# A change to a kernel

A Trainium2 kernel in Tile for eight cores. Each change is traced through the code before it is run; then its result is given, and at the end why.

## The inputs

From the reference program:

~~~python
kernel_name = 'mk_adaln_d1_jaxref_r8_ba7110'
~~~

The reference program's inputs, by name, type and shape, before any split over the cores:

~~~text
L0_attn_x: bfloat16 [1, 2048, 128]
L0_attn_w_qkv: bfloat16 [128, 16, 192]
L0_attn_w_out: bfloat16 [16, 64, 128]
L0_ffn_Wr: bfloat16 [8, 128]
L0_ffn_br: bfloat16 [8]
L0_ffn_W1: bfloat16 [8, 512, 128]
L0_ffn_b1: bfloat16 [8, 512]
L0_ffn_W2: bfloat16 [8, 128, 512]
L0_ffn_b2: bfloat16 [8, 128]
L0_c: bfloat16 [1, 128]
L0_wmod: bfloat16 [128, 768]
~~~

## The kernel

This version passes the check below. Parts that the changes do not touch are left out, as marked.

~~~python
import concourse.bass as bass
import concourse.tile as tile
from concourse import mybir
F32 = mybir.dt.float32
BF = mybir.dt.bfloat16
ALU = mybir.AluOpType
ACT = mybir.ActivationFunctionType
AX = mybir.AxisListType
ET = mybir.EngineType
GROUPS = [list(range(8))]
# ... lines 11 to 17 stand in the diff
    return {
        "L0_ffn_W1": (SHARD8, None, None),
        "L0_ffn_W2": (SHARD8, None, None),
    }
def kernel(tc, ins, outs):
    nc = tc.nc
    x = ins["L0_attn_x"]
    wqkv = ins["L0_attn_w_qkv"]
    wout = ins["L0_attn_w_out"]
    Wr, br = ins["L0_ffn_Wr"], ins["L0_ffn_br"]
    W1, b1, W2, b2 = ins["L0_ffn_W1"], ins["L0_ffn_b1"], ins["L0_ffn_W2"], ins["L0_ffn_b2"]
    c_in, wmod = ins["L0_c"], ins["L0_wmod"]
    out = outs[0]
    NP = len(PIECES)
    with (
        tc.sbuf_pool(name="const", bufs=1) as cp,
        tc.sbuf_pool(name="work", bufs=2) as wp,
# ... lines 35 to 41 stand in the diff
        hall1 = cp.tile([128, 8, 64], BF, name="hall1")
        hall2 = cp.tile([128, 8, 128], BF, name="hall2")
        wall = cp.tile([128, 8, WC], BF, name="wall")
        orecv = [cp.tile([128, 8, n // 8], BF, name=f"orecv{i}") for i, (_, n) in enumerate(PIECES)]
        yrecv = [cp.tile([n // 8, 8, 128], BF, name=f"yrecv{i}") for i, (_, n) in enumerate(PIECES)]
        xs0 = cp.tile([128, 4, 128], BF, name="xs0")
        xo1 = cp.tile([64, 128], BF, name="xo1")
        xo2 = cp.tile([128, 128], BF, name="xo2")
# ... lines 50 to 63 stand in the diff
        nc.sync.dma_start(out=w2n[:], in_=W2[0])
        b1o = cp.tile([128, 4], BF, name="b1o")
        b2o = cp.tile([128, 1], BF, name="b2o")
        with nc.allow_non_contiguous_dma(reason="one small bias vector, loaded once"):
            nc.sync.dma_start(out=b1o[:], in_=b1[bass.ds(pid_sp, 1), :].rearrange("o (c p) -> p (o c)", p=128))
            nc.sync.dma_start(out=b2o[:], in_=b2[bass.ds(pid_sp, 1), :].rearrange("o p -> p o"))
        wo = cp.tile([128, 8, 128], BF, name="wo")
        nc.sync.dma_start(out=wo[:], in_=wout.rearrange("(r h) d e -> (h d) r e", h=2))
        b1z = cp.tile([128, 128], BF, name="b1z")
        nc.sync.dma_start(out=b1z[0:32, :], in_=b1.rearrange("e (c p) -> (e c) p", p=128))
# ... lines 74 to 76 left out
        nc.sync.dma_start(out=brn[:], in_=br[:].unsqueeze(0))
# ... lines 78 to 80 left out
        for i, (t0, n) in enumerate(PIECES):
# ... lines 82 to 86 left out
        epsc = cp.tile([128, 1], F32, name="epsc")
# ... lines 88 to 94 left out
        identf = cp.tile([128, 128], F32, name="identf")
        nc.gpsimd.affine_select(out=identf[:], in_=onesf[:], compare_op=ALU.is_equal, fill=0.0,
                                base=0, pattern=[[1, 128]], channel_multiplier=-1)
        ident = cp.tile([128, 128], BF, name="ident")
        nc.gpsimd.tensor_copy(ident[:], identf[:])
        wq = cp.tile([128, 3, 2, 64], BF, name="wq")
        mod = cp.tile([128, 6], F32, name="mod")
        sc1 = cp.tile([128, 2], F32, name="sc1")
        gate = cp.tile([128, 2], F32, name="gate")
        sg = cp.tile([128, 1], F32, name="sg")
        sil = cp.tile([128, 1], F32, name="sil")
        sil2 = cp.tile([128, 2], BF, name="sil2")
        def warm(k, cols=512):
            w = psS.tile([128, 2, 512], F32, name="warm", tag="S")
            for j in range(k):
                nc.tensor.matmul(w[:, j % 2, 0:cols], lhsT=zer[:, 0:128], rhs=zer[:, 0:cols], start=True, stop=True)
        def gates():
            gmag = cp.tile([128, 2], F32, name="gmag")
            gsgn = cp.tile([128, 2], F32, name="gsgn")
            nc.vector.scalar_tensor_tensor(out=gmag[:], in0=mod[:, 2::3], scalar=-1.0, in1=mod[:, 2::3],
                                           op0=ALU.mult, op1=ALU.max)
            nc.vector.tensor_scalar(gsgn[:], mod[:, 2::3], 0.0, 2.0, op0=ALU.is_ge, op1=ALU.mult)
            nc.vector.tensor_scalar_max(gmag[:], gmag[:], 0.25)
            nc.vector.scalar_tensor_tensor(out=gate[:], in0=gsgn[:], scalar=-1.0, in1=gmag[:],
                                           op0=ALU.add, op1=ALU.mult)
# ... lines 120 to 126 stand in the diff
            if c == 1:
                return hall1[:], [hall1[:, 2 * t:2 * t + 2, :].rearrange("e r p -> e (r p)") for t in range(4)]
            r0 = 4 * (c - 2)
            return hall2[:, r0:r0 + 4, :], [hall2[:, r0 + t, :] for t in range(4)]
        def evac(eng, o, i):
            if eng == "a":
                nc.scalar.copy(o, i)
            else:
                nc.vector.tensor_copy(o, i)
        def kq_mm(c, w):
            ps = psM.tile([128, 512], F32, name="psqk", tag="m")
            nc.tensor.matmul(ps[:], lhsT=wq[:, w, :, :].rearrange("e h d -> e (h d)"), rhs=hsrc(c)[0], start=True, stop=True)
            return ps
        def v_mm(c):
            psv = psM.tile([128, 4, 2, 64], F32, name="psv", tag="m")
            for t in range(4):
                nc.tensor.matmul(psv[:, t, :, :].rearrange("p h d -> p (h d)"), lhsT=hsrc(c)[1][t],
                                 rhs=wq[:, 2, :, :].rearrange("e h d -> e (h d)"), start=True, stop=True)
            return psv
        def kqv(c, engs="vvv"):
            cs = slice(c * 512, (c + 1) * 512)
            ps = kq_mm(c, 1)
            yield
            evac(engs[0], kT[:, cs], ps[:])
            ps = kq_mm(c, 0)
            yield
            evac(engs[1], qT[:, cs], ps[:])
            ps = v_mm(c)
            yield
            evac(engs[2], v[:, c * 4:(c + 1) * 4, :, 0:64], ps[:])
        wown = cp.tile([128, WC], BF, name="wown")
        w2g = cp.tile([128, 512], BF, name="w2g")
        nb1T = cp.tile([128, 32], F32, name="nb1T")
        wrT = cp.tile([128, 8], F32, name="wrT")
# ... lines 161 to 164 left out
        cz = cp.tile([128, 128], BF, name="cz")
# ... lines 166 to 174 left out
        def weights(cc):
# ... lines 176 to 195 left out
            inc = cc.remote_dma_broadcast_einops(wall[:], wown[:], remote_sem=cc.sems[0], repeat="R p f -> S p R f")
            cc.wait_inc(cc.sems[0], inc, acquire=[wall[:]])
        def tables():
# ... lines 199 to 212 left out
            nc.tensor.transpose(psb[:, 32:40], wrn[:], ident[0:8, 0:8])
            yield
            nc.gpsimd.tensor_tensor(out=b2z[0:8, :], in0=b2n[:], in1=gB[0:8, 1, :], op=ALU.mult)
            nc.gpsimd.tensor_tensor(out=wog[:], in0=wo[:], in1=gB[:, 0, :].unsqueeze(1).to_broadcast([128, 8, 128]),
                                    op=ALU.mult)
            nc.vector.tensor_scalar_mul(nb1T[:], psb[:, 0:32], -1.0)
            nc.vector.tensor_copy(wrT[:], psb[:, 32:40])
            brf = cp.tile([1, 8], F32, name="brf")
            nc.vector.tensor_copy(brf[:], brn[:])
            yield
            psr = psM.tile([128, 8], F32, name="psbr", tag="m")
            nc.tensor.matmul(psr[:], lhsT=onesf[0:1, :], rhs=brf[:], start=True, stop=True)
            yield
            nc.vector.tensor_copy(brB[:], psr[:])
        def constants_T():
            pst = psM.tile([8, 128], BF, name="pscz", tag="m")
            nc.tensor.transpose(pst[:], wall[:, :, 1024], ident[:])
            yield
            nc.vector.tensor_copy(cz[0:8, :], pst[:])
# ... lines 232 to 248 stand in the diff
            us = chunk_units(q0, n)
            for ui, (u, used) in enumerate(us):
                steps.append((ci, u, used, ui == 0, ui == len(us) - 1))
        S, P, ACC = {}, {}, {}
        def qk(i):
            ci, u, used, _, _ = steps[i]
            s = psS.tile([128, 2, 512], F32, name="s", tag="S")
            for (j, so, t0, w) in u:
# ... lines 257 to 271 stand in the diff
            P[i] = p
        def pv(i):
# ... lines 274 to 299 stand in the diff
            nc.vector.tensor_copy(oT[:, q0:q0 + n], pst[:, 0:nt, :].rearrange("p t q -> p (t q)"))
        def a2a(cc, i):
            t0, n = PIECES[i]
            inc = cc.remote_dma_broadcast_einops(
                orecv[i][:], oT[:, t0:t0 + n].rearrange("p (s f) -> p s f", s=8),
                remote_sem=cc.sems[1 + 2 * i], rearrange="R p S f -> S p R f")
            cc.wait_inc(cc.sems[1 + 2 * i], inc, acquire=[orecv[i][:]])
        def result(cc, i, y):
            m = PIECES[i][1] // 8
            inc = cc.remote_dma_broadcast_einops(yrecv[i][:], y[0:m, :], remote_sem=cc.sems[2 + 2 * i],
                                                 repeat="R p e -> S p R e")
            cc.wait_inc(cc.sems[2 + 2 * i], inc, acquire=[yrecv[i][:]])
        def store(i):
            t0, n = PIECES[i]
            return nc.sync.dma_start(out=out[0, t0:t0 + n, :].rearrange("(r p) e -> p r e", r=8), in_=yrecv[i][:])
        def outproj(i, psx, rs_):
            m = PIECES[i][1] // 8
            for r in rs_:
                nc.tensor.matmul(psx[0:m, :], lhsT=orecv[i][:, r, :], rhs=wog[:, r, :], start=(r == 0), stop=(r == 7))
        def ln2_stats(i, psx, tail):
            m = PIECES[i][1] // 8
            x2 = wp.tile([128, 128], F32, name="x2", tag="x2")
            nc.vector.tensor_add(x2[0:m, :], psx[0:m, :], xown[i][:])
            st = wp.tile([128, 6], F32, name="st2", tag="st2")
            mv = wp.tile([128, 2], F32, name="mv2", tag="mv2")
            rs = wp.tile([128, 1], F32, name="rs2", tag="rs2")
            nc.vector.bn_stats(st[0:m, :], x2[0:m, :])
            nc.vector.bn_aggr(mv[0:m, :], st[0:m, :])
            if tail:
                nc.scalar.activation(rs[0:m, :], mv[0:m, 1:2], ACT.Ln, bias=epsc[0:m, :])
                nc.scalar.activation(rs[0:m, :], rs[0:m, :], ACT.Exp, scale=-0.5)
            else:
                vr = wp.tile([128, 1], F32, name="vr2", tag="vr2")
                nc.gpsimd.tensor_scalar_add(vr[0:m, :], mv[0:m, 1:2], EPS)
                nc.gpsimd.tensor_tensor(out=rs[0:m, :], in0=vr[0:m, :], in1=mhalf[0:m, 0:1], op=ALU.pow)
            return x2, mv, rs
        def ln2_norm(m, x2, mv, rs):
# ... lines 337 to 358 stand in the diff
            outproj(i, psx, range(8))
            yield
            x2, mv, rs = ln2_stats(i, psx, False)
            yield
            yield
            xn = ln2_norm(m, x2, mv, rs)
            yield
            pst = psM.tile([128, 128], F32, name="pst2", tag="m")
            nc.tensor.transpose(pst[:, 0:m], xn[0:m, :], identf[0:m, 0:m])
# ... lines 368 to 478 stand in the diff
        with tc.collective(replica_groups=GROUPS,
                           shared_outs=[hall1[:], hall2[:], wall[:]] + [t[:] for t in orecv] + [t[:] for t in yrecv],
                           sems=3 + 2 * NP) as cc:
            warm(8)
            nc.scalar.activation(sg[:], cT[:], ACT.Exp, scale=-1.0)
# ... lines 484 to 566 stand in the diff
                    return True
                except StopIteration:
                    finished.add(id(g))
                    if g in side:
                        side.remove(g)
                    return False
            def after(i, g):
                plan.append((i, g))
            for i in range(N):
                ex(i)
# ... lines 577 to 583 stand in the diff
                    pv(i - 1)
                    if steps[i - 1][4]:
                        ci = steps[i - 1][0]
# ... lines 587 to 595 stand in the diff
                for g in list(side):
# ... lines 597 to 607 stand in the diff
~~~

## The check

Each version is built for the chip and then run in the instruction-level simulator with its race detector on. The run must end, and the outputs must be finite and agree with the reference within bounds. A version can fail by a data race, a semaphore race, a deadlock, NaN or inf, wrong values, a read of memory that it has not written, or a refusal by the build. The simulator fills memory that was never written with NaN and refuses most reads of bytes that still belong to an earlier tile. Tile gives a tile its slot at its first write; tiles of one tag take their slots in the order in which the code first writes them, while other ready work may be reordered; a deadlock over slots is found when the kernel is built. The race detector takes semaphore waits and drains, with what follows from them, as order. Queue order serves between TensorE's matmuls and transposes, except in the row-tile case below; on another engine it does not order a compute instruction's write after an earlier compute instruction's read, whatever the distance. It also counts as data races, when nothing orders them, two engines on one PSUM bank and 32-partition quadrant, reads included; two matmuls from different row tiles of one tiling mode into one bank and quadrant; and two Pool instructions in which different Q7 cores both read or both write the same 16 partitions, the cores being counted from each operand's start partition. A wait on an engine's compute instruction covers its earlier compute instructions. Most reads of SBUF or PSUM bytes last written under another tensor's name are refused, padding included.

## Change 1, to the kernel above

~~~diff
--- before.py
+++ after.py
@@ -11,7 +11,7 @@
 SHARD8 = ("core_a", "core_b", "hbm")
 T = 2048
 EPS = 1e-5
-QCHUNKS = [(0, 512), (512, 512), (1024, 512), (1536, 256), (1792, 256)]
+QCHUNKS = [(0, 384), (384, 384), (768, 256), (1024, 256), (1280, 256), (1536, 256), (1792, 256)]
 PIECES = [(0, 1024), (1024, 512), (1536, 512)]
 WC = 1032
 def input_shard_spec():
@@ -35,7 +35,7 @@
         tc.sbuf_pool(name="probs", bufs=4) as pp,
         tc.psum_pool(name="psS", bufs=2) as psS,
         tc.psum_pool(name="psO", bufs=1) as psO,
-        tc.psum_pool(name="psM", bufs=2) as psM,
+        tc.psum_pool(name="psM", bufs=3) as psM,
         tc.manual_schedule(engines={ET.PE, ET.DVE, ET.Activation, ET.Pool, ET.SP}),
     ):
         nc.scalar.preload_act_table_set("natural_log_exp_and_others")
@@ -50,14 +50,13 @@
         cT = cp.tile([128, 1], BF, name="cT")
         wm = cp.tile([128, 768], BF, name="wm")
         wqn = cp.tile([128, 2, 3, 64], BF, name="wqn")
-        nc.sync.dma_start(out=xs0[:], in_=x[0, 0:512, :].rearrange("(p t) e -> p t e", t=4))
+        nc.scalar.dma_start(out=xs0[:], in_=x[0, 0:512, :].rearrange("(p t) e -> p t e", t=4))
         nc.scalar.dma_start(out=cT[:], in_=c_in.rearrange("o p -> p o"))
-        pid_act = nc.scalar.partition_id()
-        nc.scalar.dma_start(out=wqn[:].rearrange("e h s d -> e h (s d)"), in_=wqkv[:, bass.ds(pid_act * 2, 2), :])
+        nc.scalar.dma_start(out=wm[:], in_=wmod[:, :])
         pid_sp = nc.sync.partition_id()
+        nc.sync.dma_start(out=xo1[:], in_=x[0, bass.ds(pid_sp * 64 + 512, 64), :])
+        nc.sync.dma_start(out=wqn[:].rearrange("e h s d -> e h (s d)"), in_=wqkv[:, bass.ds(pid_sp * 2, 2), :])
         nc.sync.dma_start(out=xo2[:], in_=x[0, bass.ds(pid_sp * 128 + 1024, 128), :])
-        nc.sync.dma_start(out=xo1[:], in_=x[0, bass.ds(pid_sp * 64 + 512, 64), :])
-        nc.sync.dma_start(out=wm[:], in_=wmod[:, :])
         w1n = cp.tile([128, 4, 128], BF, name="w1n")
         nc.sync.dma_start(out=w1n[:], in_=W1[0].rearrange("(c p) d -> p c d", p=128))
         w2n = cp.tile([128, 512], BF, name="w2n")
@@ -120,7 +119,8 @@
         qT = cp.tile([128, T], BF, name="qT")
         kT = cp.tile([128, T], BF, name="kT")
         h0 = cp.tile([128, 512], BF, name="h0")
-        hown = cp.tile([128, 192], BF, name="hown")
+        hown1 = cp.tile([128, 64], BF, name="hown1")
+        hown2 = cp.tile([128, 128], BF, name="hown2")
         def hsrc(c):
             if c == 0:
                 return h0[:], [h0[:, t * 128:(t + 1) * 128] for t in range(4)]
@@ -232,17 +232,19 @@
         rinv = cp.tile([128, 16, 2], F32, name="rinv")
         oT = cp.tile([128, T], BF, name="oT")
         def chunk_units(q0, n):
-            kd = q0 // 128
-            segs = [(kd + i, i, n - 128 * i) for i in range(n // 128)] + [(j, 0, n) for j in range(kd)]
-            units = []
-            while segs:
-                u, used = [], 0
-                for sg_ in list(segs):
-                    if used + sg_[2] <= 512:
-                        u.append((sg_[0], used, sg_[1], sg_[2]))
-                        used += sg_[2]
-                        segs.remove(sg_)
-                units.append((u, used))
+            kd, nt = q0 // 128, n // 128
+            segs = [(kd + i, i, nt - i) for i in range(nt)] + [(j, 0, nt) for j in range(kd)]
+            units, u, used = [], [], 0
+            for (j, t0, w) in segs:
+                while w:
+                    k = min(w, 4 - used)
+                    u.append((j, used * 128, t0, k))
+                    used, t0, w = used + k, t0 + k, w - k
+                    if used == 4:
+                        units.append((u, 512))
+                        u, used = [], 0
+            if u:
+                units.append((u, used * 128))
             return units
         steps = []
         for ci, (q0, n) in enumerate(QCHUNKS):
@@ -257,15 +259,15 @@
                 for h in range(2):
                     hs = slice(h * 64, h * 64 + 64)
                     q0 = QCHUNKS[ci][0] + t0 * 128
-                    nc.tensor.matmul(s[:, h, so:so + w], lhsT=kT[hs, j * 128:(j + 1) * 128],
-                                     rhs=qT[hs, q0:q0 + w], start=True, stop=True)
+                    nc.tensor.matmul(s[:, h, so:so + w * 128], lhsT=kT[hs, j * 128:(j + 1) * 128],
+                                     rhs=qT[hs, q0:q0 + w * 128], start=True, stop=True)
             S[i] = s
         def ex(i):
             ci, u, used, _, _ = steps[i]
             p = pp.tile([128, 2, 512], BF, name="p", tag="p")
             nc.scalar.activation(p[:, :, 0:used], S[i][:, :, 0:used], ACT.Exp, scale=0.125)
             for (j, so, t0, w) in u:
-                if j >= QCHUNKS[ci][0] // 128:
+                if j == QCHUNKS[ci][0] // 128 + t0:
                     nc.gpsimd.affine_select(out=p[:, :, so:so + 128], in_=p[:, :, so:so + 128],
                                             compare_op=ALU.is_ge, fill=0.0, base=0,
                                             pattern=[[0, 2], [1, 128]], channel_multiplier=-1)
@@ -274,26 +276,24 @@
             ci, u, used, fst, lst = steps[i]
             nt = QCHUNKS[ci][1] // 128
             if fst:
-                ACC[ci] = [psO.tile([128, 4, 65], F32, name=f"acc{h}", tag=f"acc{h}") for h in range(2)]
+                ACC[ci] = psO.tile([128, 3, 2, 65], F32, name="acc", tag="acc")
             acc = ACC[ci]
-            mms = [(j, so + (t - t0) * 128, t, h) for (j, so, t0, w) in u for t in range(t0, nt) for h in range(2)]
+            mms = [(j, so + (t - t0) * 128, t, h) for (j, so, t0, w) in u for t in range(t0, t0 + w) for h in range(2)]
             for k, (j, o, t, h) in enumerate(mms):
-                nc.tensor.matmul(acc[h][:, t, :], lhsT=P[i][:, h, o:o + 128], rhs=v[:, j, h, :],
-                                 start=fst and k < 2, stop=lst and k >= len(mms) - 2, skip_group_check=True)
+                nc.tensor.matmul(acc[:, t, h, :], lhsT=P[i][:, h, o:o + 128], rhs=v[:, j, h, :],
+                                 start=fst and k == 0, stop=lst and k == len(mms) - 1, skip_group_check=True)
         def normalise(ci):
             q0, n = QCHUNKS[ci]
             nt, k0 = n // 128, q0 // 128
-            on = wp.tile([128, 4, 2, 64], BF, name="on", tag="on")
-            for h in range(2):
-                nc.vector.reciprocal(rinv[:, k0:k0 + nt, h], ACC[ci][h][:, 0:nt, 64])
-            for h in range(2):
-                nc.vector.tensor_tensor(out=on[:, 0:nt, h, :], in0=ACC[ci][h][:, 0:nt, 0:64],
-                                        in1=rinv[:, k0:k0 + nt, h].unsqueeze(2).to_broadcast([128, nt, 64]), op=ALU.mult)
+            on = wp.tile([128, 3, 2, 64], BF, name="on", tag="on")
+            nc.vector.reciprocal(rinv[:, k0:k0 + nt, :], ACC[ci][:, 0:nt, :, 64])
+            nc.vector.tensor_tensor(out=on[:, 0:nt], in0=ACC[ci][:, 0:nt, :, 0:64],
+                                    in1=rinv[:, k0:k0 + nt, :].unsqueeze(3).to_broadcast([128, nt, 2, 64]), op=ALU.mult)
             return on
         def out_T(ci, on):
             q0, n = QCHUNKS[ci]
             nt = n // 128
-            pst = psM.tile([128, 4, 128], BF, name="psto", tag="m")
+            pst = psM.tile([128, 3, 128], BF, name="psto", tag="m")
             for t in range(nt):
                 nc.tensor.transpose(pst[:, t, :], on[:, t, :, :].rearrange("p h d -> p (h d)"), ident[:])
             yield
@@ -337,22 +337,24 @@
             xn = wp.tile([128, 128], F32, name="xn2", tag="xn2")
             nc.vector.tensor_scalar(xn[0:m, :], x2[0:m, :], mv[0:m, 0:1], rs[0:m, 0:1], op0=ALU.subtract, op1=ALU.mult)
             return xn
-        def route(m, psl):
+        def route(m, psl, st):
             lg = wp.tile([128, 8], F32, name="lg", tag="lg")
             nc.vector.tensor_add(lg[0:m, :], psl[0:m, :], brB[0:m, :])
             mx = wp.tile([128, 2], F32, name="mx", tag="mx")
             nc.vector.reduce_max(mx[0:m, 0:1], lg[0:m, :], axis=AX.X)
+            yield
             sc = wp.tile([128, 8], F32, name="sc", tag="sc")
             nc.vector.scalar_tensor_tensor(out=sc[0:m, :], in0=lg[0:m, :], scalar=mx[0:m, 0:1], in1=desc8[0:m, :],
                                            op0=ALU.is_ge, op1=ALU.mult)
             nc.vector.reduce_max(mx[0:m, 1:2], sc[0:m, :], axis=AX.X)
+            yield
             oh = wp.tile([128, 8], F32, name="oh", tag="oh")
             nc.vector.tensor_scalar(oh[0:m, :], sc[0:m, :], mx[0:m, 1:2], None, op0=ALU.is_equal)
-            return oh
-        def piece(cc, i):
+            st["oh"] = oh
+        def front(cc, i, st):
             m = PIECES[i][1] // 8
-            G = 128 // m
             a2a(cc, i)
+            yield
             yield
             yield
             psx = psM.tile([128, 128], F32, name="psx", tag="m")
@@ -368,111 +370,93 @@
             yield
             h2f = wp.tile([128, 128], F32, name="h2f", tag="h2f")
             nc.vector.tensor_scalar(h2f[:, 0:m], pst[:, 0:m], sc1[:, 1:2], mod[:, 3:4], op0=ALU.mult, op1=ALU.add)
-            h2 = wp.tile([128, 128], BF, name="h2", tag="h2")
-            nc.gpsimd.tensor_copy(h2[:, 0:m], h2f[:, 0:m])
-            yield
-            def zmm(g):
-                zt = psM.tile([128, G * 4, m], F32, name="psz", tag="m")
-                for j in range(G * 4):
-                    e, k = g * G + j // 4, j % 4
-                    nc.tensor.matmul(zt[:, j, :], lhsT=wall[:, e, k * 128:(k + 1) * 128], rhs=h2[:, 0:m],
-                                     start=True, stop=True)
-                return zt
+            h2 = cp.tile([128, m], BF, name=f"h2_{i}")
+            nc.gpsimd.tensor_copy(h2[:], h2f[:, 0:m])
+            yield
             psl = psM.tile([128, 8], F32, name="psl", tag="m")
             nc.tensor.matmul(psl[0:m, :], lhsT=h2f[:, 0:m], rhs=wrT[:], start=True, stop=True)
+            st.update(x2=x2, h2=h2, m=m)
+            yield
+            for _ in route(m, psl, st):
+                yield
+        def piece(cc, i):
+            st = {}
+            yield from front(cc, i, st)
+            m, h2, oh, prev = st["m"], st["h2"], st["oh"], st["x2"]
+            def zmm(e):
+                zt = psM.tile([128, 4, m], F32, name="psz", tag="m")
+                for k in range(4):
+                    nc.tensor.matmul(zt[:, k, :], lhsT=wall[:, e, k * 128:(k + 1) * 128], rhs=h2[:], start=True, stop=True)
+                return zt
             z = zmm(0)
             yield
-            oh = route(m, psl)
-            prev = x2
-            NG = 8 // G
             hz, y = {}, {}
-            for g in range(NG + 2):
-                if g >= 2:
-                    for j in range(G):
-                        e = (g - 2) * G + j
-                        ya = wp.tile([128, 128], F32 if e < 7 else BF, name="ya", tag="ya" if e < 7 else "yo")
-                        nc.vector.scalar_tensor_tensor(out=ya[0:m, :], in0=y[g - 2][0:m, j, :], scalar=oh[0:m, e:e + 1],
-                                                       in1=prev[0:m, :], op0=ALU.mult, op1=ALU.add)
-                        prev = ya
-                if g < NG:
-                    hz[g] = wp.tile([128, G * 4, m], BF, name="hz", tag="hz")
-                    nc.vector.tensor_tensor(out=hz[g][:], in0=z[:], in1=nb1T[:, g * G * 4:(g + 1) * G * 4].unsqueeze(2)
-                                            .to_broadcast([128, G * 4, m]), op=ALU.max)
-                if g + 1 < NG:
-                    z = zmm(g + 1)
-                if 1 <= g <= NG:
-                    y[g - 1] = psM.tile([128, G, 128], F32, name="psy", tag="m")
-                    for j in range(G):
-                        e = (g - 1) * G + j
-                        for k in range(4):
-                            nc.tensor.matmul(y[g - 1][0:m, j, :], lhsT=hz[g - 1][:, j * 4 + k, :],
-                                             rhs=wall[:, e, 512 + k * 128:512 + (k + 1) * 128],
-                                             start=(k == 0), stop=False)
-                        nc.tensor.matmul(y[g - 1][0:m, j, :], lhsT=ident[:, e:e + 1].to_broadcast([128, m]), rhs=cz[:],
-                                         start=False, stop=True)
+            for e in range(10):
+                if e < 8:
+                    hz[e] = wp.tile([128, 4, m], BF, name="hz", tag="hz")
+                    nc.vector.tensor_tensor(out=hz[e][:], in0=z[:], in1=nb1T[:, e * 4:(e + 1) * 4].unsqueeze(2)
+                                            .to_broadcast([128, 4, m]), op=ALU.max)
+                if e >= 2:
+                    f = e - 2
+                    ya = wp.tile([128, 128], F32 if f < 7 else BF, name="ya", tag="ya" if f < 7 else "yo")
+                    nc.vector.scalar_tensor_tensor(out=ya[0:m, :], in0=y[f][0:m, :], scalar=oh[0:m, f:f + 1],
+                                                   in1=prev[0:m, :], op0=ALU.mult, op1=ALU.add)
+                    prev = ya
+                if e < 7:
+                    z = zmm(e + 1)
+                if 1 <= e <= 8:
+                    f = e - 1
+                    y[f] = psM.tile([128, 128], F32, name="psy", tag="m")
+                    for k in range(4):
+                        nc.tensor.matmul(y[f][0:m, :], lhsT=hz[f][:, k, :], rhs=wall[:, f, 512 + k * 128:512 + (k + 1) * 128],
+                                         start=(k == 0), stop=False)
+                    nc.tensor.matmul(y[f][0:m, :], lhsT=ident[:, f:f + 1].to_broadcast([128, m]), rhs=cz[:],
+                                     start=False, stop=True)
                 yield
             result(cc, i, prev)
-        def last_piece(cc, i):
-            m = PIECES[i][1] // 8
-            G = 512 // (4 * m)
-            a2a(cc, i)
-            warm(6, 256)
-            psx = psO.tile([128, 128], F32, name="psxl", tag="acc0")
-            outproj(i, psx, range(8))
-            st_prev = store(i - 1)
-            x2, mv, rs = ln2_stats(i, psx, True)
-            warm(6, 256)
-            xn = ln2_norm(m, x2, mv, rs)
-            pst = psO.tile([128, 128], F32, name="pst2l", tag="acc1")
-            nc.tensor.transpose(pst[:, 0:m], xn[0:m, :], identf[0:m, 0:m])
-            h2 = wp.tile([128, 128], BF, name="h2", tag="h2")
-            nc.vector.tensor_scalar(h2[:, 0:m], pst[:, 0:m], sc1[:, 1:2], mod[:, 3:4], op0=ALU.mult, op1=ALU.add)
-            h2f = wp.tile([128, 128], F32, name="h2f", tag="h2f")
-            nc.scalar.activation(h2f[:, 0:m], pst[:, 0:m], ACT.Identity, bias=mod[:, 3:4], scale=sc1[:, 1:2])
-            zs = [psS.tile([128, 2, 512 // m, m], F32, name="zl", tag="S") for _ in range(2)]
-            def zmm(g):
-                for j in range(G * 4):
-                    e, k = g * G + j // 4, j % 4
-                    o = zs[g // 2][:, g % 2, j, :]
-                    nc.tensor.matmul(o, lhsT=wall[:, e, k * 128:(k + 1) * 128], rhs=h2[:, 0:m], start=True, stop=False)
-                    nc.tensor.matmul(o, lhsT=b1z[:], rhs=ident[:, e * 4 + k:e * 4 + k + 1].to_broadcast([128, m]),
-                                     start=False, stop=True)
-            NG = 8 // G
-            assert NG == 4
-            zmm(0)
-            psl = psO.tile([128, 8], F32, name="psll", tag="acc0")
-            nc.tensor.matmul(psl[0:m, :], lhsT=h2f[:, 0:m], rhs=wrT[:], start=True, stop=True)
-            hz = []
-            for g in range(NG):
-                hz.append(cp.tile([128, 512 // m, m], BF, name=f"hzl{g}"))
-                if g < 3:
-                    nc.scalar.activation(hz[g][:], zs[g // 2][:, g % 2, :, :], ACT.Relu)
-                if g == 0:
-                    zmm(1)
-                    zmm(2)
-                    zmm(3)
-            oh = route(m, psl)
-            nc.vector.tensor_scalar_max(hz[3][:], zs[1][:, 1, :, :], 0.0)
-            y = [psM.tile([128, 4, 128], F32, name="psyl", tag="m") for _ in range(2)]
-            prev = x2
-            order = [0, 3, 1, 2]
-            for gi, g in enumerate(order):
-                for j in range(G):
-                    e = g * G + j
-                    o = y[gi // 2][0:m, (gi % 2) * G + j, :]
+        class Moe:
+            def __init__(self, i, m, h2):
+                self.i, self.m, self.h2 = i, m, h2
+                self.z, self.hz, self.y = {}, {}, {}
+            def zz(self, t):
+                m = self.m
+                self.z[t] = psS.tile([128, 2, 8, m], F32, name="zl", tag="S")
+                for g in range(2):
+                    for j in range(8):
+                        f = (t * 2 + g) * 8 + j
+                        o = self.z[t][:, g, j, :]
+                        nc.tensor.matmul(o, lhsT=wall[:, f // 4, (f % 4) * 128:(f % 4 + 1) * 128], rhs=self.h2[:],
+                                         start=True, stop=False)
+                        nc.tensor.matmul(o, lhsT=b1z[:], rhs=ident[:, f:f + 1].to_broadcast([128, m]),
+                                         start=False, stop=True)
+            def relu(self, g, eng):
+                self.hz[g] = cp.tile([128, 8, self.m], BF, name=f"hzl{self.i}_{g}")
+                src = self.z[g // 2][:, g % 2, :, :]
+                if eng == "a":
+                    nc.scalar.activation(self.hz[g][:], src, ACT.Relu)
+                else:
+                    nc.vector.tensor_scalar_max(self.hz[g][:], src, 0.0)
+            def yy(self, g, gi):
+                m = self.m
+                if gi % 2 == 0:
+                    self.y[gi // 2] = psM.tile([128, 4, 128], F32, name="psyl", tag="m")
+                for j in range(2):
+                    e = g * 2 + j
+                    o = self.y[gi // 2][0:m, (gi % 2) * 2 + j, :]
                     for k in range(4):
-                        nc.tensor.matmul(o, lhsT=hz[g][:, j * 4 + k, :], rhs=wall[:, e, 512 + k * 128:512 + (k + 1) * 128],
+                        nc.tensor.matmul(o, lhsT=self.hz[g][:, j * 4 + k, :], rhs=wall[:, e, 512 + k * 128:512 + (k + 1) * 128],
                                          start=(k == 0), stop=False)
                     nc.tensor.matmul(o, lhsT=ident[:, e:e + 1].to_broadcast([128, m]), rhs=b2z[:], start=False, stop=True)
-                for j in range(G):
-                    e = g * G + j
-                    fin = gi == 3 and j == G - 1
-                    ya = wp.tile([128, 128], BF if fin else F32, name="ya", tag="yo" if fin else "ya")
-                    nc.vector.scalar_tensor_tensor(out=ya[0:m, :], in0=y[gi // 2][0:m, (gi % 2) * G + j, :],
-                                                   scalar=oh[0:m, e:e + 1], in1=prev[0:m, :], op0=ALU.mult, op1=ALU.add)
-                    prev = ya
-            result(cc, i, prev)
-            store(i)
+            def add(self, g, gi):
+                m = self.m
+                for j in range(2):
+                    e = g * 2 + j
+                    fin = gi == 3 and j == 1
+                    ya = wp.tile([128, 128], BF if fin else F32, name="ya", tag="yo" if fin else f"ya{self.i}")
+                    nc.vector.scalar_tensor_tensor(out=ya[0:m, :], in0=self.y[gi // 2][0:m, (gi % 2) * 2 + j, :],
+                                                   scalar=self.oh[0:m, e:e + 1], in1=self.prev[0:m, :],
+                                                   op0=ALU.mult, op1=ALU.add)
+                    self.prev = ya
         def run(g):
             for _ in g:
                 pass
@@ -484,83 +468,106 @@
             st = cp.tile([128, 6, 6], F32, name="st")
             mv = cp.tile([128, 6, 2], F32, name="mv")
             rs = cp.tile([128, 6], F32, name="rs")
-            nc.vector.memset(mv[:, 5, :], 1.0)
-            tiles = [(xs0[:, t, :], t, 128) for t in range(4)] + [(xo2[:], 4, 128), (xo1[:], 5, 64)]
+            xn = cp.tile([128, 6, 128], BF, name="xn")
+            nc.vector.memset(mv[:, 4, :], 1.0)
+            tiles = [(xs0[:, t, :], 128) for t in range(4)] + [(xo1[:], 64), (xo2[:], 128)]
             def bst(t):
-                xt, _, np_ = tiles[t]
-                nc.vector.bn_stats(st[0:np_, t, :], xt)
+                nc.vector.bn_stats(st[0:tiles[t][1], t, :], tiles[t][0])
             def bag(t):
-                np_ = tiles[t][2]
-                nc.vector.bn_aggr(mv[0:np_, t, :], st[0:np_, t, :])
+                nc.vector.bn_aggr(mv[0:tiles[t][1], t, :], st[0:tiles[t][1], t, :])
+            def rsq(a, b):
+                nc.scalar.activation(rs[:, a:b], mv[:, a:b, 1], ACT.Ln, bias=epsc[:])
+                nc.scalar.activation(rs[:, a:b], rs[:, a:b], ACT.Exp, scale=-0.5)
+            def norm(t):
+                xt, np_ = tiles[t]
+                nc.vector.tensor_scalar(xn[0:np_, t, :], xt, mv[0:np_, t, 0:1], rs[0:np_, t:t + 1],
+                                        op0=ALU.subtract, op1=ALU.mult)
+            def modulate(o, i):
+                nc.vector.tensor_scalar(o, i, sc1[:, 0:1], mod[:, 0:1], op0=ALU.mult, op1=ALU.add)
+            def share(sem, hh, own):
+                inc = cc.remote_dma_broadcast_einops(hh[:], own[:], remote_sem=sem, repeat="R p f -> S p R f")
+                cc.wait_inc(sem, inc, acquire=[hh[:]])
             bst(0)
             bst(1)
+            nc.vector.tensor_scalar_add(sg[:], sg[:], 1.0)
             bst(2)
-            nc.vector.tensor_scalar_add(sg[:], sg[:], 1.0)
+            nc.vector.reciprocal(sg[:], sg[:])
             bst(3)
-            nc.vector.reciprocal(sg[:], sg[:])
+            nc.vector.tensor_mul(sil[:], sg[:], cT[:])
             bag(0)
             bag(1)
-            nc.vector.tensor_mul(sil[:], sg[:], cT[:])
+            nc.vector.tensor_copy(sil2[:, 0:1], sil[:])
             bag(2)
             bag(3)
-            nc.scalar.activation(rs[:, 0:4], mv[:, 0:4, 1], ACT.Ln, bias=epsc[:])
-            nc.scalar.activation(rs[:, 0:4], rs[:, 0:4], ACT.Exp, scale=-0.5)
-            nc.vector.tensor_copy(sil2[:, 0:1], sil[:])
+            nc.vector.tensor_sub(sil2[:, 1:2], sil[:], sil2[:, 0:1])
             bst(4)
-            nc.vector.tensor_sub(sil2[:, 1:2], sil[:], sil2[:, 0:1])
-            bst(5)
+            rsq(0, 4)
             bag(4)
-            bag(5)
-            nc.scalar.activation(rs[:, 4:6], mv[:, 4:6, 1], ACT.Ln, bias=epsc[:])
-            nc.scalar.activation(rs[:, 4:6], rs[:, 4:6], ACT.Exp, scale=-0.5)
+            rsq(4, 5)
+            nc.gpsimd.tensor_copy(wq[:].rearrange("e s h d -> e h s d"), wqn[:])
             psm = psM.tile([128, 6, 2], F32, name="psmod", tag="m")
             for j in range(6):
                 nc.tensor.matmul(psm[:, j, :], lhsT=wm[:, j * 128:(j + 1) * 128], rhs=sil2[:], start=True, stop=True)
-            xn = cp.tile([128, 6, 128], BF, name="xn")
-            def norm(t):
-                xt, _, np_ = tiles[t]
-                nc.vector.tensor_scalar(xn[0:np_, t, :], xt, mv[0:np_, t, 0:1], rs[0:np_, t:t + 1],
-                                        op0=ALU.subtract, op1=ALU.mult)
-            for t in range(4):
-                norm(t)
-            pst = psM.tile([128, 4, 128], BF, name="pst", tag="m")
-            for t in range(4):
-                nc.tensor.transpose(pst[:, t, :], xn[:, t, :], ident[:])
+            warm(2, 256)
+            pst = psO.tile([128, 4, 128], BF, name="pst", tag="acc")
+            pso = psM.tile([128, 64], BF, name="pso", tag="m")
+            norm(0)
+            norm(1)
             mod2 = cp.tile([128, 6, 2], F32, name="mod2")
             nc.vector.tensor_copy(mod2[:], psm[:])
+            norm(4)
             nc.vector.tensor_add(mod[:], mod2[:, :, 0], mod2[:, :, 1])
+            norm(2)
             nc.vector.tensor_scalar_add(sc1[:], mod[:, 1::3], 1.0)
-            norm(4)
-            nc.vector.tensor_scalar(h0[:].rearrange("e (p t) -> e t p", t=4), pst[:], sc1[:, 0:1], mod[:, 0:1],
-                                    op0=ALU.mult, op1=ALU.add)
+            norm(3)
+            nc.tensor.transpose(pst[:, 0, :], xn[:, 0, :], ident[:])
+            nc.tensor.transpose(pst[:, 1, :], xn[:, 1, :], ident[:])
+            nc.tensor.transpose(pso[:], xn[0:64, 4, :], ident[0:64, 0:64])
+            nc.tensor.transpose(pst[:, 2, :], xn[:, 2, :], ident[:])
+            nc.tensor.transpose(pst[:, 3, :], xn[:, 3, :], ident[:])
+            modulate(hown1[:], pso[:])
+            share(cc.sems[1 + 2 * NP], hall1, hown1)
+            hv = h0[:].rearrange("e (p t) -> e t p", t=4)
+            modulate(hv[:, 0:2, :], pst[:, 0:2, :])
+            nc.scalar.activation(hv[:, 2:4, :], pst[:, 2:4, :], ACT.Identity, bias=mod[:, 0:1], scale=sc1[:, 0:1])
+            warm(2, 128)
+            psq = kq_mm(0, 0)
+            psk = kq_mm(0, 1)
+            bst(5)
+            bag(5)
+            rsq(5, 6)
+            nc.vector.tensor_copy(qT[:, 0:512], psq[:])
+            nc.scalar.copy(kT[:, 0:128], psk[:, 0:128])
+            nc.scalar.copy(kT[:, 128:512], psk[:, 128:512])
+            qk(0)
             norm(5)
-            pso = psM.tile([128, 192], BF, name="pso", tag="m")
-            nc.tensor.transpose(pso[:, 64:192], xn[:, 4, :], ident[:])
-            nc.tensor.transpose(pso[:, 0:64], xn[0:64, 5, :], ident[0:64, 0:64])
-            nc.gpsimd.tensor_copy(wq[:].rearrange("e s h d -> e h s d"), wqn[:])
-            nc.vector.tensor_scalar(hown[:], pso[:], sc1[:, 0:1], mod[:, 0:1], op0=ALU.mult, op1=ALU.add)
-            psk = kq_mm(0, 1)
-            psq = kq_mm(0, 0)
-            nc.vector.tensor_copy(kT[:, 0:512], psk[:])
-            nc.scalar.copy(qT[:, 0:512], psq[:])
-            for k, (hh, hs) in enumerate(((hall1, slice(0, 64)), (hall2, slice(64, 192)))):
-                sem = cc.sems[1 + 2 * NP + k]
-                inc = cc.remote_dma_broadcast_einops(hh[:], hown[:, hs], remote_sem=sem, repeat="R p f -> S p R f")
-                cc.wait_inc(sem, inc, acquire=[hh[:]])
-            qk(0)
+            pso2 = psM.tile([128, 128], BF, name="pso2", tag="m")
+            nc.tensor.transpose(pso2[:], xn[:, 5, :], ident[:])
+            psk1 = kq_mm(1, 1)
+            modulate(hown2[:], pso2[:])
+            share(cc.sems[2 + 2 * NP], hall2, hown2)
+            nc.vector.tensor_copy(kT[:, 512:1024], psk1[:])
             psv = v_mm(0)
             nc.vector.tensor_copy(v[:, 0:4, :, 0:64], psv[:])
-            gates()
+            psq1 = kq_mm(1, 0)
             late_constants()
-            g1 = kqv(1)
+            def g1_():
+                nc.vector.tensor_copy(qT[:, 512:1024], psq1[:])
+                yield
+                ps = v_mm(1)
+                yield
+                nc.vector.tensor_copy(v[:, 4:8, :, 0:64], ps[:])
+                gates()
+            g1 = g1_()
             N = len(steps)
             first = {ci: min(i for i in range(N) if steps[i][0] == ci) for ci in range(len(QCHUNKS))}
             G2, G3 = kqv(2), kqv(3)
-            plan = [(first[1], weights(cc)), (first[1] + 1, tables()), (first[1] + 2, G2),
-                    (first[2] + 2, constants_T()), (first[2] + 4, G3)]
-            need = {1: g1, 2: G2, 3: G3, 4: G3}
+            plan = [(first[1], weights(cc)), (first[1] + 1, tables()), (first[2], G2),
+                    (first[3] + 3, constants_T()), (first[4], G3)]
+            need = {1: g1, 2: g1, 3: G2, 4: G2, 5: G3, 6: G3}
             finished = set()
             side = [g1]
+            stB, stC = {}, {}
             def step(g):
                 try:
                     next(g)
@@ -577,7 +584,9 @@
                 if i + 1 < N:
                     if steps[i + 1][3]:
                         g = need[steps[i + 1][0]]
-                        while id(g) not in finished:
+                        if g is g1 and g in side:
+                            step(g)
+                        while g is not g1 and id(g) not in finished:
                             step(g)
                     qk(i + 1)
                 if i >= 1:
@@ -587,9 +596,10 @@
                         on = normalise(ci)
                         after(i + 1, out_T(ci, on))
                         done = QCHUNKS[ci][0] + QCHUNKS[ci][1]
-                        for pi in range(NP - 1):
-                            if sum(PIECES[pi]) == done:
-                                after(i + 3, piece(cc, pi))
+                        if sum(PIECES[0]) == done:
+                            after(i + 3, piece(cc, 0))
+                        if sum(PIECES[1]) == done:
+                            after(i + 3, front(cc, 1, stB))
                 for (i0, g) in [p for p in plan if p[0] <= i]:
                     side.append(g)
                 plan = [p for p in plan if p[0] > i]
@@ -597,11 +607,57 @@
                     step(g)
             pv(N - 1)
             on = normalise(steps[N - 1][0])
-            for (_, g) in plan:
-                side.append(g)
-            side.append(out_T(steps[N - 1][0], on))
-            store(0)
+            side += [g for (_, g) in plan]
             while side:
                 for g in list(side):
                     step(g)
-            last_piece(cc, NP - 1)
+            store(0)
+            B = Moe(1, stB["m"], stB["h2"])
+            B.oh, B.prev = stB["oh"], stB["x2"]
+            B.zz(0)
+            B.relu(0, "a")
+            B.relu(1, "a")
+            oT_last = out_T(steps[N - 1][0], on)
+            run(oT_last)
+            a2a(cc, 2)
+            B.zz(1)
+            B.relu(2, "a")
+            B.relu(3, "a")
+            B.yy(0, 0)
+            B.yy(1, 1)
+            B.add(0, 0)
+            B.add(1, 1)
+            m = PIECES[2][1] // 8
+            psx = psO.tile([128, 128], F32, name="psxl", tag="acc")
+            outproj(2, psx, range(8))
+            x2, mv2, rs2 = ln2_stats(2, psx, True)
+            B.yy(2, 2)
+            B.yy(3, 3)
+            B.add(2, 2)
+            xn2 = ln2_norm(m, x2, mv2, rs2)
+            B.add(3, 3)
+            pst2 = psO.tile([128, 128], F32, name="pst2l", tag="acc")
+            nc.tensor.transpose(pst2[:, 0:m], xn2[0:m, :], identf[0:m, 0:m])
+            result(cc, 1, B.prev)
+            store(1)
+            h2 = cp.tile([128, m], BF, name="h2_2")
+            nc.vector.tensor_scalar(h2[:], pst2[:, 0:m], sc1[:, 1:2], mod[:, 3:4], op0=ALU.mult, op1=ALU.add)
+            h2f = wp.tile([128, 128], F32, name="h2f", tag="h2f")
+            nc.scalar.activation(h2f[:, 0:m], pst2[:, 0:m], ACT.Identity, bias=mod[:, 3:4], scale=sc1[:, 1:2])
+            C = Moe(2, m, h2)
+            C.prev = x2
+            C.zz(0)
+            psl = psO.tile([128, 8], F32, name="psll", tag="acc")
+            nc.tensor.matmul(psl[0:m, :], lhsT=h2f[:, 0:m], rhs=wrT[:], start=True, stop=True)
+            C.relu(0, "a")
+            run(route(m, psl, stC))
+            C.oh = stC["oh"]
+            C.zz(1)
+            C.relu(1, "a")
+            C.relu(3, "v")
+            C.relu(2, "a")
+            for gi, g in enumerate((0, 1, 3, 2)):
+                C.yy(g, gi)
+                C.add(g, gi)
+            result(cc, 2, C.prev)
+            store(2)
~~~

### Trace

1. Hunks in order.
- `QCHUNKS`: seven chunks, 384, 384, then five of 256.
- psM: `bufs` 2 to 3.
- Loads: `xs0` and `wm` on the ACT queue, `wqn` on SP with `pid_sp`; `pid_act` dropped.
- `hown` split into `hown1` and `hown2`.
- `chunk_units`: widths now in 128-blocks, segments split across units; `qk`, `ex` and `pv` follow.
- `acc`: one psO tile, `[128,3,2,65]`, instead of two; `normalise` and `out_T` follow.
- `route` becomes a generator; `front` is cut out of `piece`; `piece` handles one expert per trip.
- `last_piece` is replaced by `Moe`, with tags `S`, `m`, `ya1`/`ya2`, `yo`.
- Prologue reordered; `g1_`, `plan` and `need` rewritten; new tail for pieces 1 and 2.

2. PSUM space. The psS tile `[128,2,512]` F32 is 4 KiB, so 2 banks × 2 = 4. psO has only tag `acc`; the largest tile is 390×4 = 1560 B, 1 bank. psM `m` has 3 banks, and `[128,4,128]` F32 is exactly 2 KiB. The total is 8 of 8. `zl` `[128,2,8,64]` F32 is 4 KiB and fits `S`. SBUF growth is a few KiB of `hzl`, `h2_` and `ya` tiles.

3. `chunk_units` by hand. Chunk 0: segments (0,0,3),(1,1,2),(2,2,1) give unit 0 = (0,0,0,3),(1,384,1,1) and unit 1 = (1,0,2,1),(2,128,2,1), used 256. Chunk 1 has 15 blocks: (3,0,0,3),(4,384,1,1); (4,0,2,1),(5,128,2,1),(0,256,0,2); (0,0,2,1),(1,128,0,3); (2,0,0,3). Step counts are 2,4,4,5,6,7,8, so N=36; chunks start at 0,2,6,10,15,21,28.
Is a split diagonal segment masked wrongly? `j == QCHUNKS[ci][0] // 128 + t0`: (1,384,1,1) gives 1==1, masked; (1,0,2,1) gives 1==2, unmasked, which is right since query tile 2 lies past key tile 1. Keys below kd never match.

4. Accumulation in one bank. `start=fst and k == 0` fires once per chunk. The Trainium skill's PSUM page says that first matmul clears the bits of the whole bank on the quadrants written, and that later matmuls overwrite where the bit is clear. All outputs span 128 partitions, and (t,h) columns are disjoint. Each (t,h) therefore overwrites once and then adds. `range(t0, t0 + w)` covers exactly the segment's blocks.
`normalise` reads `ACC[ci][:, 0:nt, :, 64]`, shape [128,nt,2]. The multiply has one PSUM input, and its dims merge (130 = 2×65), so the operand is legal.

5. Row tiles. In `qk`, h=0 uses partitions 0–63 and h=1 uses 64–127, but `s[:, h, ...]` puts them in different banks. `pv` has K=128. The 64-row transpose into `pso` has a bank to itself.

6. Prologue. The `tiles` order is now xo1 at index 4 (64 rows) and xo2 at 5. Does `rsq(4, 5)` read unwritten rows of `mv`? `nc.vector.memset(mv[:, 4, :], 1.0)` fills all 128 rows, then `bag(4)` writes 0:64. Index 5 is fully written by `bag(5)` before `rsq(5, 6)`. `norm(4)` uses 64 rows, and `xn[0:64, 4, :]` is what gets transposed.
`wq` is copied from `wqn` before `kq_mm`. Both columns of `sil2` precede `psm`. `sc1` and `mod` precede `modulate`.
psO `pst` is read by DVE (`pst[:, 0:2, :]`) and ACT (`pst[:, 2:4, :]`) in one bank. Is this a collision? Both are accesses of one tile, and Tile serialises any same-bank pair of two engines within a tensor.
Semaphores: `3 + 2 * NP` = 9, and `share` uses indices 7 and 8, `a2a` 1, 3, 5, `result` 2, 4, 6, weights 0. All are distinct.
The omitted lines could still mention `pid_act`, or read `gate` inside `late_constants`, now called before `gates()`; the printed text shows neither.

7. psM order in the prologue: psm, pso, psq, psk, pso2, psk1, psv, psq1. psk takes psm's slot (`mod2` copy already issued); pso2 takes pso's (`hown1`); psk1 takes psq's; psv takes psk's (two ACT copies); psq1 takes pso2's. Every reader is written before the reuse. `acc` of chunk 0 follows pst, whose readers are already issued.

8. `g1`. At i=0 the side step copies `qT[:, 512:1024]`. At i=1, `steps[2][3]` is true, so `if g is g1 and g in side` steps to `v_mm(1)`; `qk(2)` then reads qT 384–767, written. The side step at i=1 copies v tiles 4–7, runs `gates()` and finishes. `pv(2)` runs at i=3 and needs v[4]: written. `weights` starts at i=2, after `gates`.
G2 starts at 6 and is forced complete at i=9 before `qk(10)` (chunk 3, tiles 8, 9). G3 starts at 15 and is finished before chunk 5 at 21. Chunk 2 uses tiles 6, 7 from g1.

9. Pieces. Chunk 2 ends at 1024: `out_T` runs at 11–12, `piece(cc, 0)` starts at 13. Chunk 4 ends at 1536: `out_T` at 22–23, `front` at 24. Both `a2a` calls follow the `oT` copies.

10. Do psM slots deadlock with interleaved generators? At i=16: G3 holds one, psx one, out_T(3) one; total 3. Piece 0 emits psx at 16, psl at 22, `zmm(0)` at 25, trip e at 26+e. Each trip reads z(e) and y(e-2) before writing z(e+1) and y(e-1), so it holds 2 between trips.
Rotating slots: i=27 z2=A, y0=B, psx=C; i=28 z3=A, y1=B, psx then read; i=29 z4=C, y2=A, out_T pst=B; i=30 z5=C, y3=A, pst read; i=31 z6=B, y4=C, pst2=A; i=32 z7=B, y5=C, pst2 read; i=33 y6=A, psl=B; i=34 y7=C. Every earlier occupant's read is already issued. `tables` and `weights` run at most beside out_T and G2, with some lines unseen.

11. Work tiles. `hz` bufs 2: hz[e] replaces hz[e-2], last read in trip e-1. `oh` of piece 0 is used through i=35; piece 1's is the second buffer; piece 2's follows. `x2` behaves alike: x2 of piece 0 is last read at e=2, i=28, where piece 1's is the second buffer. `h2` is now one cp tile per piece by name.

12. Tail. The while loop finishes `result(cc, 0, ...)` and sets `stB["oh"]` before `B.oh`. `B.zz(0)` takes S slots whose exps are issued. In each bank the start/stop pairs finish before the next start. Tag `acc`, bufs 1: psxl is read by the x2 add before pst2l; pst2l is read by h2 (DVE) and h2f (ACT) before psll.
C's z0 and z1 take B's slots after relus 0–3 are issued. `C.relu(3, "v")` and ACT's relu(2) read different banks of one tile. In `C.yy(1, 1)`, `start=True` lands in a bank whose group 0 is complete and only read, so data stay. `hzl{i}_{g}` names are unique. `yo` is used three times with 2 buffers; the third waits for result 0's broadcast to finish. `store(1)` and `store(2)` each follow their `result`.

13. Weighing: no fault was found. The riskiest new accesses are the single-bank `acc`, closed by `start=fst and k == 0`, and the `m` slots at i=27–34, closed by reads preceding both writes in each trip. The remaining doubt lies in the omitted `late_constants`, `weights` and `tables`. The forecast is that the version passes.

Verdict before the run: it passes the check (chance of passing: 82 in 100).

### Result

The version passed the check.

## Why change 1 passed

A near version deadlocked:

~~~text
concourse.bass_interp.DeadlockException: Deadlock detected!
Tile psx_882 (needed by I-883, InstMatmult from kernel.py::318) is waiting for a slot of tag 'm' of pool 'psM' (bufs=2); all of that tag's slots are held by psy_876, psz_871.
If the tiles on a line above must be live at the same time, raise bufs= for their tag or give some of them another tag.
Core 0, ins I-884, InstMatmult from kernel.py::318 deadlocked waiting for instruction I-883, InstMatmult from kernel.py::318 to start in instruction I-884
Core 0, ins I-885, InstMatmult from kernel.py::318 deadlocked waiting for instruction I-884, InstMatmult from kernel.py::318 to start in instruction I-885
[cut]
~~~

From that version to this one (the hunks that bear on the fault; 12 others are left out):

~~~diff
--- before.py
+++ after.py
@@ -36,5 +36,5 @@
         tc.psum_pool(name="psS", bufs=2) as psS,
         tc.psum_pool(name="psO", bufs=1) as psO,
-        tc.psum_pool(name="psM", bufs=2) as psM,
+        tc.psum_pool(name="psM", bufs=3) as psM,
         tc.manual_schedule(engines={ET.PE, ET.DVE, ET.Activation, ET.Pool, ET.SP}),
     ):
@@ -275,24 +277,22 @@
             nt = QCHUNKS[ci][1] // 128
             if fst:
-                ACC[ci] = [psO.tile([128, 4, 65], F32, name=f"acc{h}", tag=f"acc{h}") for h in range(2)]
+                ACC[ci] = psO.tile([128, 3, 2, 65], F32, name="acc", tag="acc")
             acc = ACC[ci]
-            mms = [(j, so + (t - t0) * 128, t, h) for (j, so, t0, w) in u for t in range(t0, nt) for h in range(2)]
+            mms = [(j, so + (t - t0) * 128, t, h) for (j, so, t0, w) in u for t in range(t0, t0 + w) for h in range(2)]
             for k, (j, o, t, h) in enumerate(mms):
-                nc.tensor.matmul(acc[h][:, t, :], lhsT=P[i][:, h, o:o + 128], rhs=v[:, j, h, :],
-                                 start=fst and k < 2, stop=lst and k >= len(mms) - 2, skip_group_check=True)
+                nc.tensor.matmul(acc[:, t, h, :], lhsT=P[i][:, h, o:o + 128], rhs=v[:, j, h, :],
+                                 start=fst and k == 0, stop=lst and k == len(mms) - 1, skip_group_check=True)
         def normalise(ci):
             q0, n = QCHUNKS[ci]
             nt, k0 = n // 128, q0 // 128
-            on = wp.tile([128, 4, 2, 64], BF, name="on", tag="on")
-            for h in range(2):
-                nc.vector.reciprocal(rinv[:, k0:k0 + nt, h], ACC[ci][h][:, 0:nt, 64])
-            for h in range(2):
-                nc.vector.tensor_tensor(out=on[:, 0:nt, h, :], in0=ACC[ci][h][:, 0:nt, 0:64],
-                                        in1=rinv[:, k0:k0 + nt, h].unsqueeze(2).to_broadcast([128, nt, 64]), op=ALU.mult)
+            on = wp.tile([128, 3, 2, 64], BF, name="on", tag="on")
+            nc.vector.reciprocal(rinv[:, k0:k0 + nt, :], ACC[ci][:, 0:nt, :, 64])
+            nc.vector.tensor_tensor(out=on[:, 0:nt], in0=ACC[ci][:, 0:nt, :, 0:64],
+                                    in1=rinv[:, k0:k0 + nt, :].unsqueeze(3).to_broadcast([128, nt, 2, 64]), op=ALU.mult)
             return on
         def out_T(ci, on):
             q0, n = QCHUNKS[ci]
             nt = n // 128
-            pst = psM.tile([128, 4, 128], BF, name="psto", tag="m")
+            pst = psM.tile([128, 3, 128], BF, name="psto", tag="m")
             for t in range(nt):
                 nc.tensor.transpose(pst[:, t, :], on[:, t, :, :].rearrange("p h d -> p (h d)"), ident[:])
~~~

The deciding place is tag `m` where piece 0's expert loop overlaps `front(cc, 1, stB)`. At i=27, trip e=1 leaves `psz` for expert 2 and `psy` for expert 0 live; then `psx` for piece 1 needs a slot. `psM` with `bufs=3` gives it the third.

The near version had `bufs=2`. Its message says `psx_882` waits while `psy_876` and `psz_871` hold every slot of `m`.

The near version's `QCHUNKS`, `chunk_units` and `front` are not printed. With the earlier kernel's units, which come to 3, 7, 11, 7 and 8 steps, and the `front` above, `psx` also falls at i=27. The message does not print the rest of the cycle. Likely, the `psx` matmuls block the PE order, and at i=28 `pv(27)` and `normalise` of the fourth chunk are written before trip e=2. The DVE reads that would release both tiles, `hz` and `ya`, therefore stand behind a `normalise` that needs the blocked `pv`.

In the passing version the same order occurs at i=27 and 28, but `psx` has a slot, so `pv(27)` runs and the reads follow.

The bank for the third slot comes from merging two accumulators into `psO.tile([128, 3, 2, 65], F32, name="acc", tag="acc")`: 4+1+3 = 8 banks. The single `start=fst and k == 0` keeps that merged bank correct under the PSUM page's bank-wide clearing rule.

On a chip. No chip run of this version is shown, and a pass in the simulator leaves that open.

The trace in hindsight. The forecast was right. Step 10 decided it: z2, y0 and `psx` fill three slots at i=27, and its rotation through i=34 recounts correctly. Steps 2 and 4 close the bank total and the merged accumulator.

One false generality, step 10: "Each trip reads z(e) and y(e-2) ... so it holds 2 between trips". Trips 0 and 1 read no y, and trips 8 and 9 read no z. Trip 0 leaves only z1, trips 7 and 8 leave only one y, and trip 9 leaves none; two is the maximum.

Step 10 tested the slots by count and did not follow `pv(27)` and `normalise` at i=28, which likely closed the near version's cycle. Its clause on `tables` and `weights`, and step 6's on `late_constants`, rested on left-out lines; the pass settles those for the simulator.

To carry over. When generators that share a PSUM tag are interleaved under a manual schedule, count the tiles live at each first write, and check whether the reads that free a slot stand behind work that needs the blocked engine.
